# A change to a kernel

A Trainium2 kernel in raw Bass for eight cores. Each change is traced through the code before it is run; then its result is given, and at the end why.

## The inputs

The reference program's inputs, by name, type and shape, before any split over the cores:

~~~text
L0_attn_x: float32 [8, 2048, 1024]
L0_attn_Wq: float32 [1024, 1024]
L0_attn_Wk: float32 [1024, 1024]
L0_attn_Wv: float32 [1024, 1024]
L0_attn_Wo: float32 [1024, 1024]
L0_attn_bo: float32 [1024]
L0_attn_rel_emb: float32 [17]
L0_ffn_wqkv: float32 [2, 1024, 1536]
L0_ffn_q_scale: float32 [2, 64]
L0_ffn_k_scale: float32 [2, 64]
L0_ffn_wo: float32 [2, 512, 1024]
L0_ffn_ln_g: float32 [2, 1024]
L0_ffn_ln_b: float32 [2, 1024]
L0_ffn_w1: float32 [2, 1024, 5460]
L0_ffn_b1: float32 [2, 5460]
L0_ffn_w2: float32 [2, 2730, 1024]
L0_ffn_b2: float32 [2, 1024]
~~~

## The kernel

This version passes the check below. Parts that the changes do not touch are left out, as marked.

~~~python
import numpy as np
import concourse.bass as bass
import concourse.mybir as mybir
from concourse.bass_utils import run_bass_kernel_spmd
from collections import namedtuple
from contextlib import ExitStack
F32 = mybir.dt.float32
BF16 = mybir.dt.bfloat16
U8 = mybir.dt.uint8
AF = mybir.ActivationFunctionType
ALU = mybir.AluOpType
AX = mybir.AxisListType
S = 2048
DM = 1024
NK = 22
# ... lines 16 to 27 left out
def prepack(inputs):
# ... lines 29 to 65 left out
    w1 = np.asarray(inputs["L0_ffn_w1"], f32)
# ... lines 67 to 106 left out
    half = np.arange(128) // 64 * 64 + (np.arange(128) % 64 + 32) % 64
    cols = [np.tile(t[l], 2)[i] for l in (0, 1) for t in (qs, ks) for i in (np.arange(128), half)]
# ... lines 109 to 121 left out
    def tick(self, *event):
        self.n += self.by
        self.table[event] = self.n
        return self.sem, self.by
    def at(self, *event):
        return self.sem, (self.by if self.counted is None else self.counted[event])
    def latest(self):
        return self.sem, self.n
COMPUTE_SIGNALS = (
# ... lines 131 to 133 left out
    "hf", "ac", "wo", "res",
    "lcast", "lsq", "lst", "lmu", "lvar", "lrs", "lrs_sb", "lsub", "lapply", "lapply_p", "w1", "gelu", "mtt", "w2", "w2res")
# ... lines 136 to 146 left out
DORDER = ("d0 d1 d23", "f d0 f d1 c d23 f", "f f d0 f f d1 f c f d23 f",
          "f f f d0 f f f d1 f f c f d23 f f")
# ... lines 149 to 173 left out
def weave(p):
    if p == 8:
        return parts("o", range(16))
    q, kk = parts("q", range(4)), parts("k", range(4))
    n2q, n2k, bc = parts("n2q", (0,)), parts("n2k", (0,)), parts("bc", (0,))
    out = q + kk[:6] + n2q + kk[6:]
# ... lines 180 to 187 left out
def weave_slots(p):
    out, count, closed = [], len(weave(p)), {}
    groups = [(g.kind, g.b) for g in weave(p) if closes(g)]
    for g, gr in enumerate(weave(p)):
# ... lines 192 to 194 left out
        elif p == 7:
# ... lines 196 to 214 left out
def group_left(k, n):
    p, kind, b = GROUPS[n]
    return k.s.res.at("d", b // 8, b % 8) if kind == "o" else k.s.taken.at(n)
def dense_views(k):
# ... lines 219 to 224 left out
    v.X = k.HF[:, :, :].rearrange("p a t -> p (a t)")[:, 0:8 * S].rearrange("p (a t) -> p a t", a=8)
# ... lines 226 to 232 left out
    v.NW, v.RB, v.U = k.SMB[:, 10:14, :], k.SMB[:, 14, 0:16], k.SMB[:, 3, :]
    v.RT1, v.RT2, v.GX = k.RS[:, 0, :], k.RS[:, 1, :], k.RSF[:, 1024:2048]
    v.CX = [k.R2[:, :], k.SMB[:, 15:23, :].rearrange("p a b -> p (a b)").bitcast(F32)]
# ... lines 236 to 239 left out
    v.bias = [k.DS[:, 32 + 4 * j:36 + 4 * j] for j in range(2)]
    return v
def value_rows(v, p, c, h, bank):
    lo = 64 if bank else 128 * h
# ... lines 244 to 259 left out
LUNITS = local_units()
NLG = len(LUNITS)
# ... lines 262 to 267 left out
def soft_norms(l):
    def steps(tag, t, first, sums, applied):
        return SoftNorm(tag, t, range(first, first + 8), sums, range(applied, applied + 8))
    if l:
        return steps(("il", 1), 0, 27, 35, 37), steps(("il", 1), 1, 47, 55, 57)
    return (SoftNorm("ln1", 1, (-7, -7, -6, -6, -5, -5, -4, -4), -3, (0, 0, 1, 1, 2, 2, 3, 3)),
            steps("ln1", 2, 5, 13, 15), steps("ln1", 3, 24, 32, 34),
            steps(("il", 0), 0, 34, 43, 45), steps(("il", 0), 1, 54, 62, 64))
def soft_before(l, tag, t):
    order = [(norm.tag, norm.t) for layer in (0, 1) for norm in soft_norms(layer)]
    i = order.index((tag, t))
    return order[i - 1] if i else ("ln1", 0)
def local_plan(l):
    plan = {n: [] for n in range(LFIRST, NLG + 2)}
# ... lines 282 to 294 left out
    for norm in soft_norms(l):
        fill += [(norm.sums, LGroup("sm", norm.t, norm.tag)), (norm.sums + 1, LGroup("sq", norm.t, norm.tag))]
    for n, g in fill:
        plan[n].insert(1, g)
    plan[NLG + 1] += [LGroup("o", 3, d) for d in range(8)]
    return plan
LPLAN = [local_plan(l) for l in (0, 1)]
LORDER = [[g for n in sorted(plan) for g in plan[n]] for plan in LPLAN]
def lleft(k, l, g):
    if g.kind == "o":
        return k.s.res.at("l", l, g.b, g.i)
    if g.kind == "sm":
        return k.s.lmu.at(g.i, g.b)
    if g.kind == "sq":
# ... lines 309 to 314 left out
def lbank(k, l, g):
    return k.bank(3, LORDER[l].index(g) % 2)
def block_side(b, p, kind):
    return 2 * (4 * b + p) + (kind[0] == "k")
def local_views(k):
# ... lines 320 to 336 left out
    v.SQ = [k.SMB[:, lo:lo + 4, :].rearrange("p a b -> p (a b)") for lo in (4, 10)]
    v.ones, v.perm, v.BD = k.SMB[:, 0, :], k.SMB[:, 8, :], k.SMB[:, 9, :]
    v.WC, v.C = k.SMB[:, 2:4, :].rearrange("p a b -> p (a b)"), k.SMB[:, 3, :]
    v.CX = k.SMB[:, 15:23, :].rearrange("p a b -> p (a b)").bitcast(F32)
    v.RT1, v.RT2, v.NM, v.INV = k.RS[:, 0, :], k.RS[:, 1, :], k.RS[:, 2, :], k.RS[:, 3, :]
    v.LT = [k.R2[:, :], k.LT[:, :]]
    v.rc, v.tiny = k.DS[:, 48:64], k.SMALL[:, 137:138]
    v.bias = [k.DS[:, 44 + l:45 + l] for l in range(2)]
# ... lines 345 to 347 left out
def soft_square(k, tag, t, d):
    if d >= 4:
        return k.RH[:, d - 4, :]
    lo = (75776 if (tag, t) == ("ln1", 0) else 40960) + 1024 * d
    return k.POOL[:, lo:lo + 1024].bitcast(BF16)
def ffn_weights(k, pos):
    return k.POOL[:, 53248 + 6144 * (pos % 3):59392 + 6144 * (pos % 3)].bitcast(BF16)
def w1_view(k, th, kk):
    return ffn_weights(k, 30 * th + kk)[:, 0:2048].rearrange("p (c x j) -> p c x j", c=8, x=2)
def w2_view(k, th, d):
    return ffn_weights(k, 30 * th + NK + d)[:, 0:2816].rearrange("p (k j) -> p k j", k=NK)
def ffn_loaded(k, l, pos):
    return (k.s.ld_f0, k.s.ld_f1, k.s.ld_f2)[pos % 3].at(l, pos)
def ffn_used(k, l, pos):
    th, i = divmod(pos, 30)
    return k.s.w1.at(l, th, 2 * i + 1) if i < NK else k.s.w2.at(l, th, 2 * (i - NK) + 1)
def w1_width(kk):
    return min(128, 2730 - 128 * kk)
def tail_rows(half):
    return slice(64 * half, 64 * half + 42)
def ffn_bank(k, th, n, part):
    return k.bank((0, 1, 3)[(60 * th + n) % 3], part)
def ffn_free(k, l, th, n):
    m = 60 * th + n - 3
    th0, n0 = m // 60, m % 60
    return k.s.mtt.at(l, th0, n0) if n0 < 2 * NK else k.s.w2res.at(l, th0, n0 - 2 * NK)
def ffn_ln(l, th):
    if th == 0:
        return ((("il", l), 2, 6), (("il", l), 3, 20))
    return (("fl", 0, 2), ("fl", 1, 16)) if l == 1 else ()
def gelu_slot(k, i):
    lo = 45056 + 2048 * (i % 4)
    return k.POOL[:, lo:lo + 2048].bitcast(F32)
def lnp(k, l, name):
    lo, n = {"lg": (0, 8), "lb": (8, 8), "b2": (16, 8), "b1a": (24, 22), "b1g": (46, 22)}[name]
    return k.SMALL[:, 68 * l + lo:68 * l + lo + n]
def tensor_program(k, e):
    tensor_dense(k, e)
# ... lines 386 to 397 stand in the diff
    off = 0 if tag[0] == "il" and d >= 4 else 1
    return k.XT[:, d, off + 512 * t:off + 512 * t + 512]
def ln_squares(k, t):
    sq = k.POOL[:, 73728:81920].bitcast(BF16) if t % 2 else k.SQT.ap()
    return sq.rearrange("p (d t) -> p d t", d=8)
def ln_shared(tag, t, d):
    return d % 2 == 1 and (tag == "ln1" or (tag == "fl") == (t >= 2))
def ln_applied(k, tag, t, d):
    return (k.s.lapply_p if ln_shared(tag, t, d) else k.s.lapply).at(tag, t, d)
def ln_temp(k, d):
    return k.RS[:, (0, 1, 3)[d % 3], :]
# ... lines 409 to 415 stand in the diff
        e.wait_ge(*ln_applied(k, tag, before, 7))
# ... lines 417 to 427 stand in the diff
        if gr.kind == "q" and gr.part == 0:
            e.wait_ge(*(k.s.ld_x0, k.s.ld_x1, k.s.ld_x2, k.s.ld_x3)[gr.b].at())
            if gr.b == 0:
                e.wait_ge(*k.s.ld_w0.at(0))
        if gr == Granule("v", 0, 0):
            e.wait_ge(*k.s.ld_wvd.at(0))
        tensor_granule(k, e, v, 0, gr)
    tensor_scores(k, e, v, 0)
    tensor_scores(k, e, v, 1)
    for n in range(NG):
# ... lines 438 to 441 left out
        for gr in granules:
            if gr == Granule("q", 0, 0):
                e.wait_ge(*(k.s.ld_w1 if p % 2 else k.s.ld_w0).at(p))
            elif gr == Granule("v", 0, 0):
                e.wait_ge(*k.s.ld_wvd.at(value_set(p, "v")))
            elif gr == Granule("o", 0, 0):
# ... lines 448 to 453 left out
    tensor_stats(k, e, "ln1", 0)
    tensor_dense_out(k, e, v, 2)
    tensor_dense_out(k, e, v, 3)
def tensor_dense_out(k, e, v, t):
    e.wait_ge(*k.s.normd.at(7, t))
    if t == 2:
        e.wait_ge(*k.s.res.at("d", 1, 7))
    for d in range(8):
        i = 8 * (t - 2) + d
        if i >= 4:
            e.wait_ge(*k.s.res.at("d", 2 + (i - 4) // 8, (i - 4) % 8))
        for p in range(8):
            mm = e.matmul(k.bank(3 * (i % 4 // 2), i % 2), v.WO[p // 4][:, p % 4, 128 * d:128 * d + 128],
                          v.CTX[:, p, 512 * t:512 * t + 512], start=p == 0, stop=p == 7)
        mm.then_inc(*k.s.wo.tick("d", t, d))
def tensor_granule(k, e, v, p, gr):
    n = group_number(value_set(p, gr.kind), gr.kind, gr.b)
    out = k.bank(3, n % 2)
    if n >= 2 and gr.part == 0:
        e.wait_ge(*group_left(k, n - 2))
    if gr.kind in ("q", "k"):
        side = 0 if gr.kind == "q" else 1
        for c in (2 * gr.part, 2 * gr.part + 1):
            mm = e.matmul(out, v.WQK[p % 2][:, side, c, :], v.X[:, c, 512 * gr.b:512 * gr.b + 512],
                          start=c == 0, stop=c == 7)
    elif gr.kind == "v":
        half = gr.part // 2
        tok = 256 * gr.b + 128 * half
        for c in range(4 * (gr.part % 2), 4 * (gr.part % 2) + 4):
            mm = e.matmul(out[:, 256 * half:256 * half + 256], v.X[:, c, tok:tok + 128],
                          v.WV[:, c, :], start=c == 0, stop=c == 7)
    elif gr.kind == "o":
# ... lines 486 to 488 left out
        for j in (2 * gr.part, 2 * gr.part + 1):
            mm = e.matmul(out, v.WO[j // 4][:, j % 4, 128 * d:128 * d + 128],
                          v.CTX[:, j, 512 * t:512 * t + 512], start=j == 0, stop=j == 7)
    elif gr.kind in ("n2q", "n2k"):
        sq = v.SQ0 if p == 0 and gr.kind == "n2k" else v.SQ
        for t in (2 * gr.part, 2 * gr.part + 1):
            e.wait_ge(*k.s.sqd.at(p, gr.kind, t))
            mm = e.matmul(out, v.NW[:, t, :], sq[:, t, :], start=t == 0, stop=t == 3)
    else:
        e.wait_ge(*k.s.rb.at(p, "n2k"))
        mm = e.matmul(out[:, 0:16], k.SMB[:, 0, :], v.RB, start=True, stop=True)
    if closes(gr):
        mm.then_inc(*k.s.grp.tick(n))
def tensor_scores(k, e, v, n):
# ... lines 503 to 506 left out
    for c, lo, hi, col in dense_pieces(u):
        for h in range(2):
            head = slice(64 * h, 64 * h + 64)
            mm = e.matmul(k.bank(n % 2, h)[:, col:col + hi - lo],
                          v.K[p % 2][head, 128 * c:128 * c + 128],
                          v.Q[p % 2][head, 512 * u.qt + lo:512 * u.qt + hi], start=True, stop=True)
    mm.then_inc(*k.s.score.tick(n))
def tensor_context(k, e, v, n):
# ... lines 515 to 519 left out
        before = (p, u.qt - 1) if u.qt else (p - 1, 3)
        e.wait_ge(*k.s.ctxc.at(*before))
        e.wait_ge(*k.s.ctxt.at(*before))
    if u.kind in ("d0", "d1", "d23"):
        e.wait_ge(*k.s.tri.at(n))
    pieces = dense_pieces(u)
    for i, (c, lo, hi, col) in enumerate(pieces):
        start, stop = u.first and i == 0, u.last and i == len(pieces) - 1
        for bank in range(2):
            for h in range(2):
                mm = e.matmul(k.bank(2, bank)[64 * h:64 * h + 64, lo:hi], value_rows(v, p, c, h, bank),
                              a[:, 512 * h + col:512 * h + col + hi - lo], start=start, stop=stop)
    mm.then_inc(*k.s.ctxd.tick(n))
def tensor_local(k, e, l):
    v = local_views(k)
    e.wait_ge(*k.s.ld_mask.at("all"))
    e.wait_ge(*k.s.bd.at("ones"))
    if l == 0:
        e.wait_ge(*k.s.res.at("d", 3, 7))
        e.wait_ge(*k.s.lapply.at("ln1", 0, 6))
        e.wait_ge(*k.s.lsub.at("ln1", 0, 7))
# ... lines 541 to 558 stand in the diff
    if n >= 2:
        e.wait_ge(*lleft(k, l, LORDER[l][n - 2]))
    if g.kind in ("q", "k", "v") and g.i == 0:
        e.wait_ge(*k.s.hf.at("x2" if l else "ln1", g.b, 7))
    if g.kind in ("q", "k"):
        if g.b == 0 and g.kind == "q":
            e.wait_ge(*(k.s.ld_wq, k.s.ld_wk, k.s.ld_wl, k.s.ld_wl)[g.i].at(l))
        w = v.WQK[g.i][g.kind == "k"]
        for c in range(8):
            tok = (1 if c < 4 else 0) + 512 * g.b
            mm = e.matmul(out, w[:, c, :], k.HF[:, c, tok:tok + 512], start=c == 0, stop=c == 7)
    elif g.kind == "v":
        if g.b == 0 and g.i == 0:
            e.wait_ge(*k.s.ld_wv.at(l))
        for c in range(8):
            tok = (1 if c < 4 else 0) + 512 * g.b + 128 * g.i
            mm = e.matmul(out, k.HF[:, c, tok:tok + 128], v.WV[:, c, :], start=c == 0, stop=c == 7)
    elif g.kind in ("qr", "kr"):
        e.wait_ge(*k.s.act_l.at(l, g.kind[0], g.b, g.i))
        mm = e.matmul(out, v.perm, v.QB[block_side(g.b, g.i, g.kind) % 4], start=True, stop=True)
    elif g.kind in ("qn", "kn"):
        e.wait_ge(*k.s.sql.at(l, g.kind[0], g.b, g.i))
        mm = e.matmul(out, v.BD, v.SQ[g.kind == "kn"], start=True, stop=True)
    elif g.kind == "o":
        if g.i == 0:
            e.wait_ge(*k.s.normd.at("l", l, g.b, 3))
            if g.b == 0:
                e.wait_ge(*k.s.ld_wo.at(l))
        for p in range(4):
            mm = e.matmul(out, v.WO[:, p, 128 * g.i:128 * g.i + 128], v.Q[g.b % 2][p],
                          start=p == 0, stop=p == 3)
    else:
        tag, t = g.i, g.b
        e.wait_ge(*(k.s.lcast if g.kind == "sm" else k.s.lsq).at(tag, t, 7))
        for d in range(8):
            mm = e.matmul(out, v.ones, hf_block(k, t, d) if g.kind == "sm" else soft_square(k, tag, t, d),
                          start=d == 0, stop=d == 7)
    mm.then_inc(*k.s.grp.tick("l", l, g))
def tensor_local_scores(k, e, v, l, n):
# ... lines 598 to 601 left out
    for jj, lo, hi, col in PIECES[u.kind]:
        kk = v.K[(i if jj >= 0 else i - 4) % 6]
        for h in range(2):
            head = slice(64 * h, 64 * h + 64)
            mm = e.matmul(k.bank(n % 2, h)[:, col:col + hi - lo], kk[head, 128 * (jj % 4):128 * (jj % 4) + 128],
                          v.Q[u.b % 2][u.p][head, lo:hi], start=True, stop=True)
    mm.then_inc(*k.s.score.tick("l", l, n))
def tensor_local_context(k, e, v, l, n):
# ... lines 610 to 619 left out
        e.wait_ge(*k.s.ctxc.at(*before))
        e.wait_ge(*k.s.ctxt.at(*before))
    e.wait_ge(*k.s.tri.at("l", l, n))
    pieces = PIECES[u.kind]
    for i, (jj, lo, hi, col) in enumerate(pieces):
        vv = v.V[(u.b if jj >= 0 else u.b - 1) % 3][:, jj % 4, 128 * u.p:128 * u.p + 128]
        start, stop = u.first and i == 0, u.last and i == len(pieces) - 1
        for bank in range(2):
            for h in range(2):
                mm = e.matmul(k.bank(2, bank)[64 * h:64 * h + 64, lo:hi],
# ... lines 630 to 661 stand in the diff
            if half == 0:
                e.wait_ge(*ffn_loaded(k, l, 30 * th + NK + d))
            if n < 2:
                e.wait_ge(*k.s.mtt.at(l, th, 2 * NK - 4 + n))
            e.wait_ge(*ffn_free(k, l, th, 2 * NK + n))
            for kk in range(NK - 1):
                e.matmul(ffn_bank(k, th, 2 * NK + n, 0), w[:, kk, :],
                         k.MC[:, kk, 512 * half:512 * half + 512], start=kk == 0, stop=False)
            if half == 1:
                if n == 1:
                    e.wait_ge(*k.s.mtt.at(l, th, 2 * NK - 1))
                for m in (n - 1, n):
                    rows = tail_rows(m % 2)
# ... lines 675 to 688 stand in the diff
    e.memset(k.XT[:, 0:6, 0:1], 0.0).then_inc(*k.s.init.tick("xtpad"))
    e.memset(k.SMB[:, 0, :], 1.0).then_inc(*k.s.init.tick("ones"))
    e.memset(v.V[0][:, :, 64:128], 1.0).then_inc(*k.s.init.tick("v0"))
    e.memset(v.V[1][:, :, 64:128], 1.0).then_inc(*k.s.init.tick("v1"))
    for gr in FIRST[:FIRST.index(Granule("n2q", 0, 0))]:
        if closes(gr):
            vector_take(k, e, v, 0, gr)
    e.wait_ge(*k.s.ld_tbl.at("all"))
    e.tensor_scalar(v.far_scale, v.r16, 0.125, None, op0=ALU.mult).then_inc(*k.s.init.tick("r16"))
    e.tensor_reduce(v.relmax, v.rel, axis=AX.X, op=ALU.max,
# ... lines 699 to 702 left out
    e.tensor_reduce(k.DS[:, 40:44], k.RS[:, 0, 0:256].rearrange("p (a b) -> p a b", a=4), axis=AX.X, op=ALU.max,
                    apply_absolute_value=True).then_inc(*k.s.init.tick("qk"))
    e.wait_ge(*k.s.init.at("qk"))
    for l in range(2):
        e.tensor_scalar(w.bias[l], k.DS[:, 40 + 2 * l:41 + 2 * l], k.DS[:, 41 + 2 * l:42 + 2 * l], -16.0,
                        op0=ALU.mult, op1=ALU.mult).then_inc(*k.s.init.tick())
# ... lines 709 to 717 left out
    for n in range(NG + 5):
# ... lines 719 to 726 left out
        if 0 <= n - 7 * NU - 26 < 8:
            vector_soft_cast(k, e, "ln1", 0, n - 7 * NU - 26)
# ... lines 729 to 734 left out
        if n == 7 * NU:
            e.memset(k.HF[:, :, 0:1], 0.0).then_inc(*k.s.init.tick("hfpad"))
# ... lines 737 to 740 left out
def vector_near(k, e, v, n):
# ... lines 742 to 747 left out
    e.tensor_tensor(s, s, v.GX[:, lo:lo + w].unsqueeze(1).to_broadcast([128, 2, w]),
                    op=ALU.mult).then_inc(*k.s.near.tick(n))
def vector_take(k, e, v, p, gr):
    n = group_number(value_set(p, gr.kind), gr.kind, gr.b)
    src = k.bank(3, n % 2)
    cols = slice(512 * gr.b, 512 * gr.b + 512)
    e.wait_ge(*k.s.grp.at(n))
    if gr.kind in ("q", "k"):
        dst = v.Q[p % 2] if gr.kind == "q" else v.K[p % 2]
        e.tensor_copy(dst[:, cols], src).then_inc(*k.s.taken.tick(n))
    elif gr.kind == "v":
        j = value_set(p, "v")
        dst = v.V[j % 2][:, 4 * gr.b:4 * gr.b + 4, :].rearrange("p c (g j) -> p c g j", g=3)
        if j < 2 and gr.b == 0:
            e.wait_ge(*k.s.init.at(f"v{j}"))
        e.tensor_copy(dst[:, :, 0:3:2, :],
                      src.rearrange("p (c g j) -> p c g j", c=4, g=2)).then_inc(*k.s.taken.tick(n))
    elif gr.kind == "o":
        t, d = gr.b // 8, gr.b % 8
        xt = k.XT[:, d, 1 + 512 * t:513 + 512 * t]
        e.scalar_tensor_tensor(xt, src, k.BO[:, d:d + 1], xt, op0=ALU.add,
                               op1=ALU.add).then_inc(*k.s.res.tick("d", t, d))
    elif gr.kind in ("n2q", "n2k"):
# ... lines 771 to 773 left out
        e.tensor_scalar(v.RB[:, lo:lo + 8], v.Sel, col, None,
                        op0=ALU.mult).then_inc(*k.s.rb.tick(p, gr.kind))
    else:
# ... lines 777 to 779 left out
        e.tensor_tensor(v.prod.rearrange("p (h t) -> p h t", h=2),
                        src[:, 0:8].rearrange("p (h t) -> p h t", h=2),
                        v.kmax.unsqueeze(2).to_broadcast([128, 2, 4]),
                        op=ALU.mult).then_inc(*k.s.taken.tick(n))
        e.wait_ge(*k.s.taken.at(n))
        e.tensor_tensor(v.pmax, v.prod[:, 0:4], v.prod[:, 4:8], op=ALU.max).then_inc(*k.s.prod.tick(p))
def vector_bias(k, e, v, p):
    e.wait_ge(*k.s.bias_e.at(p))
    e.tensor_scalar(v.bias[p % 2], v.root, v.relmax, -0.125, op0=ALU.mult,
                    op1=ALU.mult).then_inc(*k.s.biasd.tick(p))
def vector_turn(k, e, v, n):
    p, u = n // NU, UNITS[n % NU]
    e.wait_ge(*k.s.ctxd.at(n))
    e.transpose(v.RT1, k.bank(2, 1)).then_inc(*k.s.ctxt.tick(p, u.qt))
# ... lines 794 to 804 left out
def vector_local(k, e, l):
    v = local_views(k)
    for n in range(LFIRST, NLG + 2):
        for g in LPLAN[l].get(n - 1, ()):
            if g.kind in ("qn", "kn"):
                vector_local_take(k, e, v, l, g)
        for g in LPLAN[l][n]:
            if g.kind in ("qr", "kr", "o", "sq") and n <= NLG:
# ... lines 813 to 823 left out
        if n == NLG + 1:
            vector_local_inverse(k, e, v, l, NLG - 1)
            for g in LPLAN[l][n]:
                vector_local_take(k, e, v, l, g)
def vector_local_take(k, e, v, l, g):
    bank, side = lbank(k, l, g), g.kind[0]
    if g.kind in ("qr", "kr"):
# ... lines 831 to 834 left out
        e.scalar_tensor_tensor(bank, bank, qs_turned, v.CB[side][:, 1, :], op0=ALU.mult,
                               op1=ALU.mult).then_inc(*k.s.dve.tick())
        e.wait_ge(*k.s.dve.latest())
        e.wait_ge(*k.s.t1.at(l, s))
        e.scalar_tensor_tensor(v.T1[s % 2], v.T1[s % 2], qs, bank, op0=ALU.mult,
                               op1=ALU.add).then_inc(*k.s.dve_l.tick(l, *g))
    elif g.kind in ("qn", "kn"):
        i = 4 * g.b + g.i
        if side == "q":
            dst = v.Q[g.b % 2][g.i]
            if g.b >= 2:
                e.wait_ge(*lgrp(k, l, LGroup("o", g.b - 2, 7)))
        else:
            dst = v.K[i % 6]
# ... lines 849 to 852 left out
        e.scalar_tensor_tensor(dst, v.L, 1e12, v.T1[side == "k"], op0=ALU.min,
                               op1=ALU.mult).then_inc(*k.s.dve_l.tick(l, *g))
    elif g.kind == "o":
# ... lines 856 to 859 left out
        e.tensor_tensor(xt, bank, xt, op=ALU.add).then_inc(*k.s.res.tick("l", l, g.b, g.i))
    else:
# ... lines 862 to 864 left out
        e.scalar_tensor_tensor(v.INV, bank, 1.0 / DM, v.INV, op0=ALU.mult,
                               op1=ALU.subtract).then_inc(*k.s.lvar.tick(tag, t))
def vector_soft_cast(k, e, tag, t, d):
    if t > 0:
        e.wait_ge(*k.s.hf.at(tag, t - 1, 7))
    e.wait_ge(*(k.s.res.at("d", t, d) if tag == "ln1" else k.s.res.at("l", tag[1], t, d)))
    e.tensor_copy(hf_block(k, t, d), ln_source(k, tag, t, d)).then_inc(*k.s.lcast.tick(tag, t, d))
def vector_soft_apply(k, e, v, l, tag, t, d):
    tmp = v.LT[d % 2]
    before, t0, d0 = (tag, t, d - 2) if d >= 2 else soft_before(l, tag, t) + (d + 6,)
    if before[0] == "il":
        e.wait_ge(*k.s.hf.at(before, t0, d0))
    else:
        e.wait_ge(*ln_applied(k, before, t0, d0))
    e.wait_ge(*k.s.lrs.at(tag, t))
    e.tensor_tensor(tmp, ln_source(k, tag, t, d), v.NM, op=ALU.add).then_inc(*k.s.lsub.tick(tag, t, d))
    if d % 2 == 0:
        dst = tmp if tag[0] == "il" else ln_source(k, tag, t, d)
        e.wait_ge(*k.s.lsub.at(tag, t, d))
        e.tensor_tensor(dst, tmp, v.INV, op=ALU.mult).then_inc(*k.s.lapply.tick(tag, t, d))
def vector_local_turn(k, e, v, l, n):
    u = LUNITS[n]
    e.wait_ge(*k.s.ctxd.at("l", l, n))
    e.transpose(v.RT1, k.bank(2, 1)).then_inc(*k.s.ctxt.tick("l", l, u.b, u.p))
def vector_local_inverse(k, e, v, l, n):
    u = LUNITS[n]
    i = 4 * u.b + u.p
    e.wait_ge(*k.s.ctxt.at("l", l, u.b, u.p))
    e.tensor_scalar(v.rc, v.RT1.rearrange("p (b i) -> p b i", i=32)[:, :, 0], 1e-30,
                    None, op0=ALU.max).then_inc(*k.s.dve.tick())
    e.wait_ge(*k.s.dve.latest())
    e.reciprocal(v.rc, v.rc).then_inc(*k.s.dve.tick())
    e.wait_ge(*k.s.dve.latest())
    if i:
        e.wait_ge(*k.s.normd.at("l", l, *divmod(i - 1, 4)))
    e.transpose(v.RT2, v.rc.unsqueeze(2).to_broadcast([128, 16, 32])).then_inc(
# ... lines 901 to 907 stand in the diff
    e.wait_ge(*k.s.lrs.at(tag, t))
    for d in rows:
        if tag[0] == "il":
            if (t, d) >= (0, 3):
                t0, d0 = (t, d - 3) if d >= 3 else (t - 1, d + 5)
                if t0 >= 0:
                    e.wait_ge(*k.s.hf.at(tag, t0, d0))
        elif k.s.lapply.n:
            e.wait_ge(*k.s.lapply.latest())
            if k.s.lsub.n >= 3 and (t, d) >= (0, 3):
                t0, d0 = (t, d - 3) if d >= 3 else (t - 1, d + 5)
                if ln_shared(tag, t0, d0):
                    e.wait_ge(*k.s.lapply_p.at(tag, t0, d0))
        e.scalar_tensor_tensor(ln_temp(k, d), total, -1.0 / DM, ln_source(k, tag, t, d),
                               op0=ALU.mult, op1=ALU.add).then_inc(*k.s.lsub.tick(tag, t, d))
    for d in rows:
        tmp = ln_temp(k, d)
        if ln_shared(tag, t, d):
            continue
        dst = tmp if tag[0] == "il" else ln_source(k, tag, t, d)
        e.wait_ge(*k.s.lsub.at(tag, t, d))
        e.tensor_tensor(dst, tmp, inverse, op=ALU.mult).then_inc(*k.s.lapply.tick(tag, t, d))
def vector_ln1(k, e):
    e.wait_ge(*k.s.normd.at(7, 3))
    vector_ln_var(k, e, "ln1", 0)
    for d in range(0, 8, 2):
        vector_dense_out(k, e, 2, (d, d + 1))
        vector_ln_apply(k, e, "ln1", 0, (d, d + 1))
    vector_dense_out(k, e, 3, range(8))
def vector_ln_block(k, e, tag, t):
    vector_ln_var(k, e, tag, t)
    for d in range(0, 8, 2):
        vector_ln_apply(k, e, tag, t, (d, d + 1))
def vector_dense_out(k, e, t, rows):
    for d in rows:
# ... lines 943 to 945 left out
        e.scalar_tensor_tensor(xt, k.bank(3 * (i % 4 // 2), i % 2), k.BO[:, d:d + 1], xt, op0=ALU.add,
                               op1=ALU.add).then_inc(*k.s.res.tick("d", t, d))
def vector_ffn(k, e, l):
    tag = ("il", l)
    for th in range(2):
        for i in range(2 * NK):
            kk, half = i // 2, i % 2
            aw = w1_width(kk)
            e.wait_ge(*k.s.gelu.at(l, th, i))
            rows = tail_rows(half) if kk == NK - 1 else slice(0, 128)
            e.scalar_tensor_tensor(k.MC[rows, kk, 512 * half:512 * half + 512],
                                   ffn_bank(k, th, i, 0)[0:aw], lnp(k, l, "b1a")[0:aw, kk:kk + 1],
                                   gelu_slot(k, i)[0:aw], op0=ALU.add,
                                   op1=ALU.mult).then_inc(*k.s.mtt.tick(l, th, i))
            for block, t, at in ffn_ln(l, th):
                if i == at + 2:
                    vector_ln_var(k, e, block, t)
                elif 0 <= i - at - 4 < 8:
                    vector_ln_apply(k, e, block, t, (i - at - 4,))
        if l == 1:
            e.wait_ge(*(k.s.ld_acc1 if th else k.s.ld_acc0).at())
        for n in range(16):
            d, half = n // 2, n % 2
            tok = 1 + 1024 * th + 512 * half
            xt = k.XT[:, d, tok:tok + 512]
            e.wait_ge(*k.s.w2.at(l, th, n))
            e.scalar_tensor_tensor(xt, ffn_bank(k, th, 2 * NK + n, 0), lnp(k, l, "b2")[:, d:d + 1], xt,
                                   op0=ALU.add, op1=ALU.add).then_inc(*k.s.w2res.tick(l, th, n))
def scalar_program(k, e):
    scalar_dense(k, e)
    scalar_ln_mean(k, e, "ln1", 0)
    scalar_ln_scale(k, e, "ln1", 0)
    scalar_ln_out(k, e, "ln1", 0, range(8))
    for l in (0, 1):
        scalar_local(k, e, l)
# ... lines 981 to 986 stand in the diff
    scalar_root(k, e, v, 0)
    e.wait_ge(*k.s.ld_lnp.at())
    e.wait_ge(*k.s.init.at("eps"))
    for n in range(NG + 3):
        if n < NG:
            if n % NU == 0:
                e.wait_ge(*k.s.biasd.at(n // NU))
            scalar_prob(k, e, v, n)
        if n >= 3 and UNITS[(n - 3) % NU].last:
            scalar_context(k, e, v, n - 3)
        if 0 <= n - 7 * NU - 27 < 8:
            scalar_soft_square(k, e, "ln1", 0, n - 7 * NU - 27)
# ... lines 999 to 1002 left out
def scalar_prob(k, e, v, n):
    p, u = n // NU, UNITS[n % NU]
    w = dense_width(u)
    bias = v.bias[p % 2][:, u.qt:u.qt + 1]
# ... lines 1007 to 1009 left out
    e.activation(both_heads(v.A[n % NA], 0, w), both_heads(k.ps[n % 2][:, :], 0, w), AF.Exp, bias=bias,
                 scale=v.far_scale if u.kind == "f" else 0.125).then_inc(*k.s.prob.tick(n))
def scalar_context(k, e, v, n):
# ... lines 1013 to 1018 left out
    e.copy(cx, k.bank(2, 0)).then_inc(*k.s.ctxc.tick(p, u.qt))
def scalar_root(k, e, v, p):
    e.wait_ge(*k.s.prod.at(p))
    e.activation(v.lnp, v.pmax, AF.Ln).then_inc(*k.s.bias_ln.tick(p))
    e.wait_ge(*k.s.bias_ln.at(p))
    e.activation(v.root, v.lnp, AF.Exp, scale=0.5).then_inc(*k.s.bias_e.tick(p))
def scalar_local(k, e, l):
    v = local_views(k)
    for n in range(LFIRST, NLG + 2):
        if 0 <= n + 1 < NLG:
            scalar_local_prob(k, e, v, l, n + 1)
        for g in LPLAN[l][n]:
# ... lines 1031 to 1042 left out
def scalar_local_prob(k, e, v, l, n):
# ... lines 1044 to 1048 left out
    e.activation(both_heads(v.A[n % NLA], 0, w), both_heads(k.ps[n % 2][:, :], 0, w), AF.Exp,
                 bias=v.bias[l], scale=8.0).then_inc(*k.s.prob.tick("l", l, n))
def scalar_local_take(k, e, v, l, g):
    bank = lbank(k, l, g)
    e.wait_ge(*lgrp(k, l, g))
    if g.kind == "v":
        e.copy(v.V[g.b % 3][:, g.i, :], bank).then_inc(*k.s.act_l.tick(l, *g))
    elif g.kind in ("q", "k"):
# ... lines 1057 to 1061 left out
        e.copy(v.QB[s % 4], bank).then_inc(*k.s.act_l.tick(l, *g))
    elif g.kind in ("qn", "kn"):
# ... lines 1064 to 1067 left out
        e.activation(v.L, bank, AF.Ln, bias=v.tiny).then_inc(*k.s.ln_l.tick(l, *g))
        e.wait_ge(*k.s.ln_l.at(l, *g))
        e.activation(v.L, v.L, AF.Exp, scale=-0.5).then_inc(*k.s.act_l.tick(l, *g))
    else:
        tag, t = g.i, g.b
        before = soft_before(l, tag, t)
        e.wait_ge(*k.s.lapply.at(*before, 6))
        e.wait_ge(*k.s.lapply_p.at(*before, 7))
        e.activation(v.INV, bank, AF.Square, scale=1.0 / DM).then_inc(*k.s.ac.tick())
        e.activation(v.NM, bank, AF.Copy, scale=-1.0 / DM).then_inc(*k.s.lmu.tick(tag, t))
def scalar_soft_square(k, e, tag, t, d):
    e.wait_ge(*(k.s.res.at("d", t, d) if tag == "ln1" else k.s.res.at("l", tag[1], t, d)))
    if (tag, t) == ("ln1", 1):
        e.wait_ge(*k.s.lst.at("ln1", 0))
    elif (tag, t) != ("ln1", 0):
        before = soft_before(tag[1] if tag[0] == "il" else 0, tag, t)
        e.wait_ge(*k.s.lvar.at(*before))
    e.activation(soft_square(k, tag, t, d), ln_source(k, tag, t, d),
                 AF.Square).then_inc(*k.s.lsq.tick(tag, t, d))
def scalar_soft_scale(k, e, v, tag, t):
    e.wait_ge(*k.s.lvar.at(tag, t))
    e.activation(v.INV, v.INV, AF.Ln, bias=k.SMALL[:, 136:137]).then_inc(*k.s.ac.tick())
    e.wait_ge(*k.s.ac.latest())
    e.activation(v.INV, v.INV, AF.Exp, scale=-0.5).then_inc(*k.s.lrs.tick(tag, t))
def scalar_soft_out(k, e, v, tag, t, rows):
    if tag == "ln1":
        scalar_ln_out(k, e, tag, t, rows)
        return
    for d in rows:
        e.wait_ge(*ln_applied(k, tag, t, d))
        e.activation(hf_block(k, t, d), v.LT[d % 2], AF.Identity, scale=lnp(k, tag[1], "lg")[:, d:d + 1],
                     bias=lnp(k, tag[1], "lb")[:, d:d + 1]).then_inc(*k.s.hf.tick(tag, t, d))
def scalar_local_context(k, e, v, l, n):
# ... lines 1101 to 1104 left out
        e.wait_ge(*k.s.normd.at("l", l, *divmod(i - 1, 4)))
    e.copy(v.CX, k.bank(2, 0)).then_inc(*k.s.ctxc.tick("l", l, u.b, u.p))
def scalar_cast_square(k, e, tag, t, rows):
    if t >= 2 and tag == "fl":
        e.wait_ge(*k.s.lst.at(tag, t - 2))
    for d in rows:
        src = ln_source(k, tag, t, d)
        e.copy(hf_block(k, t, d), src).then_inc(*k.s.ac.tick())
        e.activation(ln_squares(k, t)[:, d, :], src, AF.Square).then_inc(*k.s.lsq.tick(tag, t, d))
def scalar_ln_mean(k, e, tag, t):
# ... lines 1115 to 1132 stand in the diff
        e.wait_ge(*ln_applied(k, tag, t, d))
        if tag == "ln1":
            e.copy(hf_block(k, t, d), ln_source(k, tag, t, d)).then_inc(*k.s.hf.tick(tag, t, d))
        else:
            l = tag[1]
            e.activation(hf_block(k, t, d), ln_temp(k, d), AF.Identity,
                         scale=lnp(k, l, "lg")[:, d:d + 1],
                         bias=lnp(k, l, "lb")[:, d:d + 1]).then_inc(*k.s.hf.tick(tag, t, d))
def scalar_ffn(k, e, l):
    tag = ("il", l)
    for th in range(2):
        for i in range(2 * NK):
            aw = w1_width(i // 2)
            e.wait_ge(*k.s.w1.at(l, th, i))
            if i >= 4:
                e.wait_ge(*k.s.mtt.at(l, th, i - 4))
            elif th == 1:
                e.wait_ge(*k.s.mtt.at(l, 0, 2 * NK - 4 + i))
            last = i // 2 == NK - 1
            gate = ffn_bank(k, th, i, 0)[64:64 + aw] if last else ffn_bank(k, th, i, 1)
            lo = 64 if last else 0
            e.activation(gelu_slot(k, i)[0:aw], gate, AF.Gelu,
                         bias=lnp(k, l, "b1g")[lo:lo + aw, i // 2:i // 2 + 1]).then_inc(*k.s.gelu.tick(l, th, i))
            if th == 0 and i < 8:
                t = 2 + i // 4
                for d in (2 * (i % 4), 2 * (i % 4) + 1):
                    e.wait_ge(*k.s.res.at("l", l, t, d))
                    scalar_cast_square(k, e, tag, t, (d,))
            for block, t, at in ffn_ln(l, th):
                if i == at + 1:
                    scalar_ln_mean(k, e, block, t)
                elif i == at + 3:
                    scalar_ln_scale(k, e, block, t)
                elif th == 0 and 0 <= i - at - 5 < 8:
                    scalar_ln_out(k, e, block, t, (i - at - 5,))
        for n in range(16):
            d, t = n // 2, 2 * th + n % 2
            e.wait_ge(*k.s.w2res.at(l, th, n))
            if l == 0:
                e.copy(hf_block(k, t, d), k.XT[:, d, 1 + 512 * t:513 + 512 * t]
                       ).then_inc(*k.s.hf.tick("x2", t, d))
            else:
                scalar_cast_square(k, e, "fl", t, (d,))
def gpsimd_program(k, e):
# ... lines 1177 to 1180 left out
    gpsimd_ln_rows(k, e, "fl", 2)
    gpsimd_ln_rows(k, e, "fl", 3)
def gpsimd_dense(k, e):
# ... lines 1184 to 1192 left out
    e.dma_start(out=k.SMB[:, 3, :], in_=k.UcH).then_inc(*k.s.ld_mask.tick())
    e.dma_start(out=k.SMB[:, 2, :], in_=k.UwH).then_inc(*k.s.ld_mask.tick())
    e.dma_start(out=k.SMB[:, 8, :], in_=k.SwapH).then_inc(*k.s.ld_mask.tick("all"))
# ... lines 1196 to 1201 left out
    e.memset(k.SMB[:, 9, :], 0.0).then_inc(*k.s.bd.tick("zero"))
    e.wait_ge(*k.s.bd.at("zero"))
    for h in range(2):
        e.memset(k.SMB[64 * h:64 * h + 64, 9, 64 * h:64 * h + 64], 1.0).then_inc(
# ... lines 1206 to 1238 left out
def gpsimd_square(k, e, v, p, side, b):
    src = (v.Q if side == "q" else v.K)[p % 2][:, 512 * b:512 * b + 512]
    sq = v.SQ0 if p == 0 and side == "k" else v.SQ
# ... lines 1242 to 1244 left out
    elif p > 0:
        e.wait_ge(*k.s.grp.at(group_number(p - 1, "n2k" if p > 1 else "n2q", 0)))
    e.tensor_tensor(sq[:, b, :], src, src, op=ALU.mult).then_inc(*k.s.sqd.tick(p, "n2" + side, b))
def gpsimd_tri(k, e, v, n):
# ... lines 1249 to 1252 left out
    if u.kind == "d23":
        for j in range(2):
            pair = both_heads(a, 256 * j, 128)
            op = e.tensor_tensor(pair, pair, v.U.unsqueeze(1).to_broadcast([128, 2, 128]), op=ALU.mult)
            op.then_inc(*(k.s.tri.tick(n) if j else k.s.tri.tick(n, 0)))
    else:
        pair = both_heads(a, 0, 128)
        e.tensor_tensor(pair, pair, v.U.unsqueeze(1).to_broadcast([128, 2, 128]),
                        op=ALU.mult).then_inc(*k.s.tri.tick(n))
def gpsimd_norm(k, e, v, n):
# ... lines 1263 to 1265 left out
    e.tensor_tensor(v.CTX[:, p, 512 * u.qt:512 * u.qt + 512], v.CX[(4 * p + u.qt) % 2], v.RT2,
                    op=ALU.mult).then_inc(*k.s.normd.tick(p, u.qt))
def gpsimd_local(k, e, l):
    v = local_views(k)
    if l == 0:
        e.wait_ge(*k.s.ctxd.at(NG - 1))
        e.dma_start(out=v.WV, in_=k.wvL[l]).then_inc(*k.s.ld_wv.tick(l))
        e.wait_ge(*k.s.lst.at("ln1", 0))
    else:
        e.wait_ge(*k.s.mtt.at(0, 1, 2 * NK - 1))
# ... lines 1276 to 1281 left out
    if l == 0:
        gpsimd_ln_rows(k, e, "ln1", 0)
# ... lines 1284 to 1290 left out
    for n in range(LFIRST, NLG + 2):
        if 0 <= n + 1 < NLG:
            gpsimd_local_mask(k, e, v, l, n + 1)
        for g in LPLAN[l][n]:
# ... lines 1295 to 1306 left out
        if n == NLG - 4:
# ... lines 1308 to 1310 left out
    gpsimd_local_norm(k, e, v, l, NLG - 1)
def gpsimd_local_side(k, e, v, l, g):
# ... lines 1313 to 1317 left out
    e.tensor_tensor(v.SQ[s % 2], v.QB[s % 4], v.QB[s % 4], op=ALU.mult).then_inc(*k.s.sql.tick(l, *g))
    e.wait_ge(*(k.s.ld_cq if g.kind == "q" else k.s.ld_ck).at(l, g.b))
    e.tensor_tensor(v.T1[s % 2], v.QB[s % 4], v.CB[g.kind][:, 0, :], op=ALU.mult).then_inc(*k.s.t1.tick(l, s))
def gpsimd_local_mask(k, e, v, l, n):
# ... lines 1322 to 1324 left out
    if u.kind == "f":
        first = both_heads(a, 0, 128)
        e.tensor_tensor(first, first, v.C.unsqueeze(1).to_broadcast([128, 2, 128]),
                        op=ALU.mult).then_inc(*k.s.tri.tick("l", l, n, 0))
# ... lines 1329 to 1331 left out
    else:
        edge, mask, w = both_heads(a, lo, 128), (k.SMB[:, 2, :] if u.kind == "a" else v.C), 128
    e.tensor_tensor(edge, edge, mask.unsqueeze(1).to_broadcast([128, 2, w]),
                    op=ALU.mult).then_inc(*k.s.tri.tick("l", l, n))
def gpsimd_soft_row(k, e, v, tag, t, d):
    tmp = v.LT[d % 2]
    dst = tmp if tag[0] == "il" else ln_source(k, tag, t, d)
    e.wait_ge(*k.s.lsub.at(tag, t, d))
    e.tensor_tensor(dst, tmp, v.INV, op=ALU.mult).then_inc(*k.s.lapply_p.tick(tag, t, d))
def gpsimd_local_norm(k, e, v, l, n):
    u = LUNITS[n]
    e.wait_ge(*k.s.inv.at("l", l, u.b, u.p))
    e.wait_ge(*k.s.ctxc.at("l", l, u.b, u.p))
    e.tensor_tensor(v.Q[u.b % 2][u.p], v.CX, v.RT2, op=ALU.mult).then_inc(
        *k.s.normd.tick("l", l, u.b, u.p))
def gpsimd_ln_rows(k, e, tag, t):
    e.wait_ge(*k.s.lrs_sb.at(tag, t))
    for d in range(1, 8, 2):
# ... lines 1350 to 1356 stand in the diff
    if i < NK:
        e.dma_start(out=w1_view(k, th, i), in_=k.w1P[l][i]).then_inc(*ld.tick(l, pos))
    else:
        e.dma_start(out=w2_view(k, th, i - NK), in_=k.w2P[l][i - NK]).then_inc(*ld.tick(l, pos))
def gpsimd_ffn(k, e, l):
    for pos in range(60):
        th, i = divmod(pos, 30)
        if pos >= 3:
            e.wait_ge(*ffn_used(k, l, pos - 3))
            gpsimd_ffn_load(k, e, l, pos)
        if l == 1 and 18 - 4 * th <= i < NK:
            gpsimd_add_input(k, e, th, i)
def gpsimd_add_input(k, e, th, kk):
    first = 18 - 4 * th
    if kk == first:
        e.wait_ge(*k.s.lapply.at(("il", 1), 3, 7))
# ... lines 1373 to 1376 left out
    for d in range(per * (kk - first), per * (kk - first) + per):
# ... lines 1378 to 1381 left out
def sync_program(k, e):
# ... lines 1383 to 1386 left out
    for t in range(4):
        for half in range(2):
            e.wait_ge(*k.s.lapply.at("fl", t, 4 * half + 2))
            e.wait_ge(*ln_applied(k, "fl", t, 4 * half + 3))
            e.dma_start(out=out[:, 4 * half:4 * half + 4, 512 * t:512 * t + 512],
                        in_=k.XT[:, 4 * half:4 * half + 4, 1 + 512 * t:513 + 512 * t]
                        ).then_inc(*k.s.st_out.tick(t, half))
    e.wait_ge(*k.s.st_out.at(3, 1))
def sync_spill(k, e, t):
    e.wait_ge(*k.s.lapply.at("ln1", t, 6))
    e.wait_ge(*ln_applied(k, "ln1", t, 7))
# ... lines 1398 to 1400 left out
def sync_dense(k, e):
# ... lines 1402 to 1412 left out
    e.dma_start(out=k.RS[:, 0, 0:256], in_=k.qkrowH).then_inc(*k.s.ld_qs.tick())
# ... lines 1414 to 1420 left out
def sync_local(k, e, l):
    v = local_views(k)
    for b in range(4):
        for side, ld in (("q", k.s.ld_cq), ("k", k.s.ld_ck)):
            if b:
                e.wait_ge(*k.s.dve_l.at(l, side + "r", b - 1, 3))
            elif l:
# ... lines 1428 to 1433 left out
def build_program(counted):
# ... lines 1435 to 1439 left out
    k.xT = dram("xT", [DM, S])
# ... lines 1441 to 1456 left out
    k.outT = dram("outT", [DM, S], kind="ExternalOutput")
    with ExitStack() as st:
        def sb(name, shape, dtype):
            return st.enter_context(nc.sbuf_tensor(name, shape, dtype))
        k.XT, k.HF = sb("XT", [128, 8, S + 1], F32), sb("HF", [128, 8, S + 1], BF16)
        k.SQT, k.RS = sb("SQT", [128, 2 * S], BF16), sb("RS", [128, 4, 512], F32)
        k.SMALL, k.SMB = sb("SMALL", [128, 144], F32), sb("SMB", [128, 24, 128], BF16)
        k.TBL, k.BO = sb("TBL", [128, 208], F32), sb("BO", [128, 8], F32)
        k.DS, k.R2 = sb("DS", [128, 72], F32), sb("R2", [128, 512], F32)
# ... lines 1466 to 1468 left out
        k.bank = lambda i, half: k.ps[i][:, 512 * half:512 * half + 512]
        k.RSF = k.RS.ap().rearrange("p a b -> p (a b)")
# ... lines 1471 to 1486 left out
def kernel(**inputs):
# ... lines 1488 to 1490 left out
    res = run_bass_kernel_spmd(nc, cores, core_ids=list(range(8)))
    return np.stack([np.asarray(r["outT"], np.float32).T for r in res.results], axis=0)
~~~

## The check

Each version is built for the chip and then run in the instruction-level simulator with its race detector on. The run must end, and the outputs must be finite and agree with the reference within bounds. A version can fail by a data race, a semaphore race, a deadlock, NaN or inf, wrong values, a read of memory that it has not written, or a refusal by the build. The simulator fills memory that was never written with NaN and refuses most reads of bytes that still belong to an earlier tile.

## Change 1, to the kernel above

~~~diff
--- before.py
+++ after.py
@@ -386,12 +386,13 @@
     for l in (0, 1):
         tensor_local(k, e, l)
         tensor_ffn(k, e, l)
-    tensor_stats(k, e, "fl", 2)
-    e.wait_ge(*k.s.w2res.at(1, 1, 15))
-    tensor_stats(k, e, "fl", 3)
 def ln_banks(k, tag, t):
-    i = 1 if (tag, t) in (("ln1", 0), ("fl", 3)) else 2
+    if (tag, t) == ("fl", 3):
+        return k.bank(0, 1), k.bank(1, 1)
+    i = 1 if tag == "ln1" else 2
     return k.bank(i, 0), k.bank(i, 1)
+def ln_moment(k, tag, t):
+    return k.R2[:, :] if (tag, t) == ("fl", 3) else k.RS[:, 2, :]
 def ln_before(tag, t):
     return {"fl": (None, 0, 1, None)}.get(tag, (None, None, None, 2))[t]
 def ln_source(k, tag, t, d):
@@ -409,7 +410,6 @@
 def hf_block(k, t, d):
     return k.HF[:, d, 1 + 512 * t:513 + 512 * t]
 def tensor_stats(k, e, tag, t):
-    total, squares = ln_banks(k, tag, t)
     before = ln_before(tag, t)
     if before is not None:
         e.wait_ge(*k.s.lapply.at(tag, before, 6))
@@ -417,11 +417,19 @@
     if tag == "ln1":
         e.wait_ge(*k.s.lcast.at(tag, t, 7))
     for d in range(8):
-        e.wait_ge(*k.s.lsq.at(tag, t, d))
-        sq = soft_square(k, tag, t, d) if tag == "ln1" else ln_squares(k, t)[:, d, :]
-        e.matmul(total, k.SMB[:, 0, :], hf_block(k, t, d), start=d == 0, stop=d == 7)
-        mm = e.matmul(squares, k.SMB[:, 0, :], sq, start=d == 0, stop=d == 7)
+        mm = tensor_stats_row(k, e, tag, t, d)
     mm.then_inc(*k.s.lst.tick(tag, t))
+def tensor_stats_row(k, e, tag, t, d):
+    total, squares = ln_banks(k, tag, t)
+    e.wait_ge(*k.s.lsq.at(tag, t, d))
+    sq = soft_square(k, tag, t, d) if tag == "ln1" else ln_squares(k, t)[:, d, :]
+    e.matmul(total, k.SMB[:, 0, :], hf_block(k, t, d), start=d == 0, stop=d == 7)
+    return e.matmul(squares, k.SMB[:, 0, :], sq, start=d == 0, stop=d == 7)
+def tensor_last_stats(k, e, d):
+    for t in (2, 3):
+        mm = tensor_stats_row(k, e, "fl", t, d)
+        if d == 7:
+            mm.then_inc(*k.s.lst.tick("fl", t))
 def tensor_dense(k, e):
     v = dense_views(k)
     for gr in FIRST:
@@ -541,18 +549,20 @@
     else:
         e.wait_ge(*k.s.w2res.at(0, 1, 15))
     for n in range(LFIRST, NLG):
-        for g in LPLAN[l][n]:
-            tensor_local_group(k, e, v, l, g)
         if n >= 0:
             e.wait_ge(*k.s.prob.at("l", l, n))
         if 0 <= n + 2 < NLG:
             tensor_local_scores(k, e, v, l, n + 2)
+        for g in LPLAN[l][n]:
+            tensor_local_group(k, e, v, l, g)
         if n >= 2:
             tensor_local_context(k, e, v, l, n - 2)
     for n in (NLG, NLG + 1):
         tensor_local_context(k, e, v, l, n - 2)
-        for g in LPLAN[l][n]:
-            tensor_local_group(k, e, v, l, g)
+    for i in range(2):
+        tensor_ffn_tile(k, e, l, 0, i)
+    for g in LPLAN[l][NLG + 1]:
+        tensor_local_group(k, e, v, l, g)
 def tensor_local_group(k, e, v, l, g):
     n = LORDER[l].index(g)
     out = k.bank(3, n % 2)
@@ -630,32 +640,35 @@
                               v.ones[:, 0:64] if bank else vv[:, 64 * h:64 * h + 64],
                               a[:, 512 * h + col:512 * h + col + hi - lo], start=start, stop=stop)
     mm.then_inc(*k.s.ctxd.tick("l", l, n))
+def tensor_ffn_tile(k, e, l, th, i):
+    kk, half = i // 2, i % 2
+    aw = w1_width(kk)
+    w = w1_view(k, th, kk)
+    if half == 0:
+        e.wait_ge(*ffn_loaded(k, l, 30 * th + kk))
+    if kk == 0:
+        e.wait_ge(*k.s.hf.at(("il", l), 2 * th + half, 7))
+    if 60 * th + i >= 3:
+        e.wait_ge(*ffn_free(k, l, th, i))
+    elif i == 2:
+        e.wait_ge(*k.s.res.at("l", l, 3, 7))
+    tok = 1 + 1024 * th + 512 * half
+    a, g = ffn_bank(k, th, i, 0), ffn_bank(k, th, i, 1)
+    for c in range(8):
+        rhs = k.HF[:, c, tok:tok + 512]
+        if kk == NK - 1:
+            mm = e.matmul(a[0:64 + aw], w[:, c, 0, 0:64 + aw], rhs, start=c == 0, stop=c == 7)
+        else:
+            e.matmul(a, w[:, c, 0, :], rhs, start=c == 0, stop=c == 7)
+            mm = e.matmul(g, w[:, c, 1, :], rhs, start=c == 0, stop=c == 7)
+    mm.then_inc(*k.s.w1.tick(l, th, i))
 def tensor_ffn(k, e, l):
-    e.wait_ge(*k.s.res.at("l", l, 3, 7))
     for th in range(2):
-        for i in range(2 * NK):
+        for i in range(0 if th else 2, 2 * NK):
             for block, t, at in ffn_ln(l, th):
                 if i == at:
                     tensor_stats(k, e, block, t)
-            kk, half = i // 2, i % 2
-            aw = w1_width(kk)
-            w = w1_view(k, th, kk)
-            if half == 0:
-                e.wait_ge(*ffn_loaded(k, l, 30 * th + kk))
-            if kk == 0:
-                e.wait_ge(*k.s.hf.at(("il", l), 2 * th + half, 7))
-            if 60 * th + i >= 3:
-                e.wait_ge(*ffn_free(k, l, th, i))
-            tok = 1 + 1024 * th + 512 * half
-            a, g = ffn_bank(k, th, i, 0), ffn_bank(k, th, i, 1)
-            for c in range(8):
-                rhs = k.HF[:, c, tok:tok + 512]
-                if kk == NK - 1:
-                    mm = e.matmul(a[0:64 + aw], w[:, c, 0, 0:64 + aw], rhs, start=c == 0, stop=c == 7)
-                else:
-                    e.matmul(a, w[:, c, 0, :], rhs, start=c == 0, stop=c == 7)
-                    mm = e.matmul(g, w[:, c, 1, :], rhs, start=c == 0, stop=c == 7)
-            mm.then_inc(*k.s.w1.tick(l, th, i))
+            tensor_ffn_tile(k, e, l, th, i)
         for n in range(16):
             d, half = n // 2, n % 2
             w = w2_view(k, th, d)
@@ -675,14 +688,23 @@
                     e.matmul(ffn_bank(k, th, 2 * NK + m, 0), w[rows, NK - 1, :],
                              k.MC[rows, NK - 1, 512 * (m % 2):512 * (m % 2) + 512], start=False,
                              stop=True).then_inc(*k.s.w2.tick(l, th, m))
+            if (l, th, half) == (1, 1, 1) and d > 0:
+                if d == 1:
+                    e.wait_ge(*k.s.lapply.at("fl", 1, 7))
+                tensor_last_stats(k, e, d - 1)
+    if l == 1:
+        tensor_last_stats(k, e, 7)
 def vector_program(k, e):
     vector_dense(k, e)
     vector_ln1(k, e)
     for l in (0, 1):
         vector_local(k, e, l)
         vector_ffn(k, e, l)
-    vector_ln_block(k, e, "fl", 2)
-    vector_ln_block(k, e, "fl", 3)
+    for t in (2, 3):
+        vector_ln_var(k, e, "fl", t)
+    for t in (2, 3):
+        for d in range(0, 8, 2):
+            vector_ln_apply(k, e, "fl", t, (d, d + 1))
 def vector_dense(k, e):
     v = dense_views(k)
     e.memset(k.SMALL[:, 136:137], 1e-5).then_inc(*k.s.init.tick("eps"))
@@ -901,7 +923,7 @@
         *k.s.inv.tick("l", l, u.b, u.p))
 def vector_ln_var(k, e, tag, t):
     e.wait_ge(*k.s.lmu.at(tag, t))
-    e.scalar_tensor_tensor(k.RS[:, 2, :], ln_banks(k, tag, t)[1], 1.0 / DM, k.RS[:, 2, :],
+    e.scalar_tensor_tensor(ln_moment(k, tag, t), ln_banks(k, tag, t)[1], 1.0 / DM, ln_moment(k, tag, t),
                            op0=ALU.mult, op1=ALU.subtract).then_inc(*k.s.lvar.tick(tag, t))
 def vector_ln_apply(k, e, tag, t, rows):
     total, inverse = ln_banks(k, tag, t)
@@ -981,6 +1003,7 @@
         scalar_ffn(k, e, l)
     for t in (2, 3):
         scalar_ln_mean(k, e, "fl", t)
+    for t in (2, 3):
         scalar_ln_scale(k, e, "fl", t)
 def scalar_dense(k, e):
     v = dense_views(k)
@@ -1115,18 +1138,19 @@
     e.wait_ge(*k.s.lst.at(tag, t))
     if k.s.lrs.n:
         e.wait_ge(*k.s.lrs.latest())
-    if t > 0 and ln_shared(tag, t - 1, 7):
+    if t > 0 and ln_shared(tag, t - 1, 7) and (tag, t) != ("fl", 3):
         e.wait_ge(*k.s.lapply_p.at(tag, t - 1, 7))
-    e.activation(k.RS[:, 2, :], ln_banks(k, tag, t)[0], AF.Square,
+    e.activation(ln_moment(k, tag, t), ln_banks(k, tag, t)[0], AF.Square,
                  scale=1.0 / DM).then_inc(*k.s.lmu.tick(tag, t))
 def scalar_ln_scale(k, e, tag, t):
+    moment = ln_moment(k, tag, t)
     e.wait_ge(*k.s.lvar.at(tag, t))
-    e.activation(k.RS[:, 2, :], k.RS[:, 2, :], AF.Ln, bias=k.SMALL[:, 136:137]).then_inc(*k.s.ac.tick())
+    e.activation(moment, moment, AF.Ln, bias=k.SMALL[:, 136:137]).then_inc(*k.s.ac.tick())
     e.wait_ge(*k.s.ac.latest())
-    e.activation(ln_banks(k, tag, t)[1], k.RS[:, 2, :], AF.Exp,
+    e.activation(ln_banks(k, tag, t)[1], moment, AF.Exp,
                  scale=-0.5).then_inc(*k.s.lrs.tick(tag, t))
     if ln_shared(tag, t, 7):
-        e.activation(k.RS[:, 2, :], k.RS[:, 2, :], AF.Exp,
+        e.activation(moment, moment, AF.Exp,
                      scale=-0.5).then_inc(*k.s.lrs_sb.tick(tag, t))
 def scalar_ln_out(k, e, tag, t, rows):
     for d in rows:
@@ -1350,7 +1374,7 @@
         tmp = ln_temp(k, d)
         dst = tmp if tag[0] == "il" else ln_source(k, tag, t, d)
         e.wait_ge(*k.s.lsub.at(tag, t, d))
-        e.tensor_tensor(dst, tmp, k.RS[:, 2, :], op=ALU.mult).then_inc(*k.s.lapply_p.tick(tag, t, d))
+        e.tensor_tensor(dst, tmp, ln_moment(k, tag, t), op=ALU.mult).then_inc(*k.s.lapply_p.tick(tag, t, d))
 def gpsimd_ffn_load(k, e, l, pos):
     th, i = divmod(pos, 30)
     ld = (k.s.ld_f0, k.s.ld_f1, k.s.ld_f2)[pos % 3]
~~~

### Trace

1. The hunks, in order.
- `tensor_program`: the tail stats for fl 2 and fl 3 go, with a `w2res(1,1,15)` wait. `ln_banks("fl",3)` becomes bank(0,1), bank(1,1); every ln1 uses ps[1]. New `ln_moment` gives fl 3 `R2` instead of `RS[:,2,:]`.
- `tensor_stats` is split into `tensor_stats_row`; new `tensor_last_stats` runs one row for t = 2 and 3.
- `tensor_local`: scores(n+2) move before the groups of n; the trailing loop issues only `LPLAN[l][NLG + 1]`, after two early FFN tiles.
- `tensor_ffn_tile` is factored out; the `res(l,3,7)` wait moves to tile 2.
- The W2 loop for l=1, th=1 gets stats rows interleaved.
- `vector_program`: var 2, var 3, then apply 2, apply 3.
- `vector_ln_var`, `scalar_ln_mean`, `scalar_ln_scale`, `gpsimd_ln_rows` use `ln_moment`.
- `scalar_program`: mean 2, mean 3, scale 2, scale 3. The wait `lapply_p(tag, t-1, 7)` is skipped for fl 3.

2. PSUM of the interleaved stats. W2 tiles use `ffn_bank(..., 0)`: (0,0), (1,0), (3,0). fl 2 uses (2,0),(2,1); fl 3 uses (0,1),(1,1). Do open accumulation groups share a bank? No: seven distinct 2 KiB banks. The Trainium skill's PSUM page says the first matmul of a group clears bits only in its own bank, so interleaving in different banks is harmless.
Were the gate tiles in (0,1),(1,1) already read? The first stats row runs at n=3 (d=1, half=1). At n=1 the PE waited `mtt.at(l, th, 2 * NK - 1)`, and every mtt waits its gelu. Closed.

3. Bank 2 before fl 2. It held fl 1's total and inverse. `ln_shared("fl",1,d)` has False for `(tag == "fl") == (t >= 2)`, so all eight fl 1 rows are Vector `lapply` events. The new wait `lapply.at("fl", 1, 7)` covers the last reader; those rows run at i=20..27 of th=1. Closed.

4. Progress of the interleave. Row d-1 needs `lsq("fl",t,d-1)`, hence `w2res` for n=2d-2 and 2d-1. Their w2 ticks come in the half==1 pass of d-1, one pass earlier on PE. At d=1 row 0 is needed, whose w2 ticks are n=0,1. After the loop row 7 follows n=15. Scalar's casts for t=2,3 also wait `lst("fl",0/1)`, ticked at tiles 2 and 16 of th=1. No cycle.
`lst` ticks fl 2 then fl 3 on PE alone; the squares matmul carrying the tick comes after the total's, and the TensorE page says matmuls complete in program order.

5. Early FFN tiles. Tile 0 writes ps[0], tile 1 ps[1], last used by scores NLG-2 and NLG-1. PE waited `prob(l,n)` through n=NLG-1, so the scores are read. Tile 2 uses ps[3] and now waits `res(l,3,7)`, the last taker of bank 3. HF is guarded by `hf(("il",l),half,7)`. `range(0 if th else 2, ...)` skips exactly tiles 0 and 1, and ffn_ln for th 0 starts at i=6, so no stats call is lost.

6. Local reorder. Could scores(n+2) need a group of plan n, now behind it? And is `LPLAN[l][NLG]` empty? The plan body and the waits in `tensor_local_scores` are left out. No finding is drawn from those lines.

7. The fl 3 moment in R2. R2 was `v.CX[0]` in the dense part and `v.LT[0]` in the local part. Layer 1's last LT read is `scalar_soft_out`, ahead of `hf(("il",1),1,7)`, which the FFN waits for; `lst("fl",3)` is far behind it. Scalar writes R2, Vector reads and rewrites it after `lmu`, Scalar does Ln and Exp after `lvar`, and GpSimd reads it after `lrs_sb`. Every R2 read has a writer before it, and GpSimd touches SBUF only. Separating R2 from RS2 also makes mean 3 safe while GpSimd still reads RS2 for fl 2. Closed for the moment buffer.

8. The removed wait had a second effect: what else did it order? Before, mean 3 waited `lapply_p("fl",2,7)`, so `lmu`, `lvar` and every fl 3 apply came after all GpSimd rows of fl 2. Now the temps must be guarded inside `vector_ln_apply`. `ln_temp` is `k.RS[:, (0, 1, 3)[d % 3], :]`:
- t=2: d=0..7 use RS 0,1,3,0,1,3,0,1. Odd rows are shared, so GpSimd reads d=1 (RS1), 3 (RS0), 5 (RS3), 7 (RS1).
- t=3: d=0 uses RS0, d=1 uses RS1, d=2 uses RS3.

The guard assumes the former user is three rows back: `(t - 1, d + 5)` for d<3. But eight rows are not a multiple of three, so at the block change that is wrong.

9. Run t=2 first. d=4 uses RS1, former user d=1, guard (2,1), shared: waited. d=6 uses RS0, former d=3, guard (2,3): waited. d=7 uses RS1, former d=4, a Vector row, covered by `lapply.latest()`. Good within the block.

10. Run t=3, rows (0,1).
- d=0 writes RS0, last used by (2,6), a Vector row; `lapply.latest()` is (2,6). It also waits `lapply_p("fl",2,5)` since d0=5 is shared.
- d=1 writes RS1. Guard: d0 = 6, `ln_shared("fl",2,6)` is False, so there is no `lapply_p` wait. The last user of RS1 is (2,7), read by GpSimd in `e.tensor_tensor(dst, tmp, ln_moment(k, tag, t), ...)`.

Does any other wait order that read before the write? `lrs("fl",3)` comes from Scalar: lst, mean 3 (guard skipped), lvar 3, scale 3; none waits on lapply_p of fl 2. `lapply.latest()` is a Vector event. `lapply_p` counts GpSimd rows 1,3,5,7 in order, and the value waited at d=0 is that of row 5. The wait for (2,7) arrives only at d=2, one instruction too late. So no.

11. Could timing or program order save it? GpSimd starts row 7 after `lsub(2,7)` and after its row 5. Vector meanwhile does lapply(2,6) and lsub(3,0), then lsub(3,1). The overview page says engines run in parallel and only semaphores order them. GpSimd's two-input op is about twice as slow as Vector's, so the overlap is even plausible in time. This write-after-read on RS1 is unordered on every schedule.

12. Other new accesses: stores wait `lapply` and `ln_applied` as before. fl 2 and fl 3 inverses live in (2,1) and (1,1), separate. No second fault appears there.

13. Weighing: the interleaving, banks and R2 close; the hidden local plan stays open. The certain fault is lsub("fl",3,1) on Vector overwriting `RS[:,1,:]` with nothing ordering it after GpSimd's read for ("fl",2,7). With the race detector on, the forecast is a data race at the tail.

Verdict before the run: it fails with a data race (chance of passing: 7 in 100).

### Result

The version failed with a data race.

~~~text
RaceCondition: Single-core race (core 0)
WRITE(RS) without proper synchronization with prior op READ(RS) which is Pool instruction #761, but this WRITE is only synchronized with Pool instructions through #760.
Prior Instruction I-20540 :  PL TensorTensor out=[dt.float32@XT_set+15368:[[16392, 128], [1, 512]]] in=[dt.float32@RS_set+512:[[2048, 128], [1, 512]], dt.float32@RS_set+1024:[[2048, 128], [1, 512]]] op=AluOpType.mult  update:S[s_lapply_p]++1
Current Instruction I-15458 : DVE TensorScalarPtr out=[dt.float32@RS_set+512:[[2048, 128], [1, 512]]] in=[dt.float32@PS0_set+512:[[1024, 128], [1, 512]], -0.0009765625, dt.float32@XT_set+3586:[[16392, 128], [1, 512]]] op0=AluOpType.mult reverse0=False op1=AluOpType.add reverse1=False apply_transpose=False is_tensor_scalar_addr=False is_scalar_tensor_tensor=True is_tensor_tensor_scan=False negate_second_output=False  update:S[s_lsub]++1
~~~

## Trying a fix

Step 10 found it. Pool #761 is fl 2 row 7, reading RS_set+512; #760 is row 5. The Vector write is fl 3 row 1. `d + 5` picks row 6; the guard must name RS1's last user, row 7. The il branch has the same slip.

~~~diff
--- before.py
+++ after.py
@@ -932,5 +932,5 @@
         if tag[0] == "il":
             if (t, d) >= (0, 3):
-                t0, d0 = (t, d - 3) if d >= 3 else (t - 1, d + 5)
+                t0, d0 = (t, d - 3) if d >= 3 else (t - 1, (6, 7, 5)[d])
                 if t0 >= 0:
                     e.wait_ge(*k.s.hf.at(tag, t0, d0))
@@ -938,5 +938,5 @@
             e.wait_ge(*k.s.lapply.latest())
             if k.s.lsub.n >= 3 and (t, d) >= (0, 3):
-                t0, d0 = (t, d - 3) if d >= 3 else (t - 1, d + 5)
+                t0, d0 = (t, d - 3) if d >= 3 else (t - 1, (6, 7, 5)[d])
                 if ln_shared(tag, t0, d0):
                     e.wait_ge(*k.s.lapply_p.at(tag, t0, d0))
~~~

Rows 0, 1 and 2 now name rows 6, 7 and 5, the last users of RS 0, 1 and 3. Row 1 of fl 3 waits for `lapply_p("fl", 2, 7)`, whose Pool row needs only the earlier `lsub`, so no cycle arises. Row 2 needs row 5, already covered. In the il branch the events exist and precede `lrs` on Scalar. The remaining risk is a fault in left-out lines or among the last stores, which the race hid; it looks small. Chance of passing: 90 in 100.

The patched version passed the check.

The run confirms that the race is gone and that no second fault shows in the simulator; the patched version was not run on a chip. The `lapply_p` hunk cures it: row 1's subtraction now waits for Pool's row 7. Row 0's multiply, which Vector issues behind that subtraction, waits too. The il hunk is not proven alone: `lrs` already orders those reads. The forecast's "needs only the earlier `lsub`" is false: that Pool row also follows `lrs_sb.at(tag, t)`, still without a cycle.

## Why change 1 failed

In the passing kernel `scalar_ln_mean` waited `lapply_p.at(tag, t - 1, 7)` before `lmu` of fl 3, which every fl 3 apply follows. That protected the temporaries although the row guard was wrong at the block change.

The deciding rule, in the Trainium skill's overview, is that engines run in parallel and only semaphores order them. A chip could let Pool read the overwritten temporary (not run).

The trace in hindsight. Steps 8 to 11 decided it, and the message confirms their pair of accesses.

Step 10's "one instruction too late" is off. Two Vector compute instructions, `lsub` (3, 1) and `lapply` (3, 0), stand between the place where the wait is needed and the wait at d=2. The finding does not depend on it.

Step 6 rests on left-out plan and score lines; the patched version keeps that reorder, so the simulator finds nothing there. It likewise passes the early tiles, the stats interleave and the R2 moment.

To carry over. When a change drops a wait that ordered one block's temporaries before the next block's, recompute which row last held each slot across the block change: with 8 rows on 3 slots and the slot index `d % 3` starting again in each block, the within-block rule of d - 3 does not carry over as d + 5.
